# A change to a kernel

A Trainium2 kernel in raw Bass. Each change is traced through the code before it is run; then its result is given, and at the end why.

## The inputs

From the reference program:

~~~python
kernel_name = 'mk_recurrent_d1_jaxref_r2_1e5ea2'
~~~

The reference program's inputs, by name, type and shape:

~~~text
L0_attn_x: float32 [16, 1024, 512]
L0_attn_W_el: float32 [512, 24]
L0_attn_b_el: float32 [24]
L0_attn_W_le: float32 [24, 512]
L0_attn_b_le: float32 [512]
L0_ffn_router_w: float32 [8, 512]
L0_ffn_expert_weights: float32 [8, 512, 512]
~~~

## The kernel

This version passes the check below. Parts that the changes do not touch are left out, as marked.

~~~python
import math
from contextlib import ExitStack
import numpy as np
import concourse.bass as bass
from concourse import mybir
F32 = mybir.dt.float32
F16 = mybir.dt.float16
I32 = mybir.dt.int32
BF16 = mybir.dt.bfloat16
ALU = mybir.AluOpType
ACT = mybir.ActivationFunctionType
AXX = mybir.AxisListType.X
RMAX = bass.bass_isa.ReduceOp.max
P = 128
HALVES = 2
GOLAY_N, GOLAY_R = 24, 12
XS = 1024.0
CS = 16384.0
WS = 16384.0
EPS = 1e-5
# ... lines 21 to 27 stand in the diff
    n = np.arange(H)
    rows, freq, weight = [], [], []
    for odd in (0, 1):
        ks = np.arange(odd, H + 1, 2)
        for kind in (np.cos, np.sin):
            for k in ks:
                if kind is np.sin and k in (0, H):
                    continue
                rows.append(kind(2 * np.pi * ((k * n) % E) / E))
                freq.append(k / E)
                weight.append((1.0 if k in (0, H) else 2.0) / E)
    C = E // P
    table = np.asarray(rows).reshape(C, P, H).transpose(1, 0, 2).reshape(P, C * H)
# ... lines 41 to 45 left out
    return np.concatenate([table, ka, w, np.broadcast_to(slope, (P, n))], axis=1)
def pair_path(NE):
    path = []
    for head in (0, *range(NE - 1, 1, -1)):
        path += [(head, b) for b in range(1, NE if head == 0 else head)]
    return path
def routing_constants(NE, cap, TB):
    path = pair_path(NE)
    head, partner = np.asarray(path).T
    low, high = np.minimum(head, partner), np.maximum(head, partner)
    q = np.arange(len(path))
    ramp = NE - np.arange(NE)
    key = NE * (NE - low) + (NE - high)
# ... lines 59 to 63 left out
    same = np.concatenate([ramp, key, head, partner, region, carry, np.arange(P)])
    return np.concatenate([np.broadcast_to(same, (P, same.size)), lane, P * lane, own, not_before], axis=1)
def build(nc, x_in, W_el, b_el, W_le, b_le, router_w, experts, consts, out):
    B, S, E = x_in.shape
    NE = experts.shape[0]
    N = B * S
    T = N // P
    C = E // P
    H = E // 2
    CH = H // P
    Q = H // 2
    TB = U * GT
# ... lines 76 to 82 stand in the diff
    NT = NX + T
    assert NX % U == 0 and T % U == 0 and T == P
    XR = NX // U
    MR = NT // U
    TROWS = NQ * T + 2 * P
# ... lines 88 to 94 stand in the diff
    pair_slots = pair_tokens.rearrange("r (c o) -> (r c) o", o=1)
    extra_dram = nc.dram_tensor("extra_sums", (NX, P, E), F32, kind="Internal").ap()
    ctx = ExitStack()
    with ctx:
        def sb(name, shape, dt=F32):
            return ctx.enter_context(nc.sbuf_tensor(name, shape, dt))
        def sem(name):
            return ctx.enter_context(nc.semaphore(name))
        w_hi = sb("w_hi", [P, NE, C, E], F16)
        w_lo = sb("w_lo", [P, NE, C, E], F16)
        arena = sb("arena", [P, 12288])
        xbuf = sb("xbuf", [P, U, GT, E])
        xT4 = sb("xT4", [P, 2, C, GT * P])
        CW = NE + 4 * NQ + NQ * TB + P + 2 + NQ + P
        cst = sb("cst", [P, C * H + 2 * C + len(BLOCKS) + CW])
        cq_hi = sb("cq_hi", [P, 2, Q], F16)
        cq_lo = sb("cq_lo", [P, 2, Q], F16)
        c_hi = sb("c_hi", [P, CH, H], F16)
        c_lo = sb("c_lo", [P, CH, H], F16)
# ... lines 114 to 119 left out
        norm2 = sb("norm2", [P, NE])
        norm_all = sb("norm_all", [P, NE])
        wscale = sb("wscale", [P, NE, 2])
        wsc = sb("wsc", [P, 1, 2])
# ... lines 124 to 142 left out
        tok = sb("tok", [P, 2, TB], I32)
        slot = sb("slot", [P, 2, TB], I32)
# ... lines 145 to 153 left out
        trow = sb("trow", [P, 2], I32)
        tokT = sb("tokT", [P, 2, P], I32)
        tdiag = sb("tdiag", [P, 2, P], F16)
        tile_tok = sb("tile_tok", [P, NT], I32)
        tile_exp = sb("tile_exp", [1, 3, P], I32)
        gidx = sb("gidx", [P, U], I32)
        sidx = sb("sidx", [P, U], I32)
# ... lines 161 to 165 left out
        tab = cst[:, 0:C * H].rearrange("p (c h) -> p c h", c=C)
        o = C * H
        ka, kw = cst[:, o:o + C], cst[:, o + C:o + 2 * C]
        o += 2 * C
        slope_c = cst[:, o:o + len(BLOCKS)]
        o += len(BLOCKS)
        ramp = cst[:, o:o + NE]
        o += NE
        key_c, first_c, second_c, region_c = (cst[:, o + NQ * i:o + NQ * (i + 1)] for i in range(4))
        o += 4 * NQ
        carry_c = cst[:, o:o + NQ * TB]
        o += NQ * TB
        iota_c = cst[:, o:o + P]
        o += P
# ... lines 180 to 189 stand in the diff
        tabf = scr[:, 2048:3072].rearrange("p (c h) -> p c h", c=C)
        cf = scr[:, 3072:4096].rearrange("p (s k h) -> p s k h", s=2, k=CH)
        welraw = scr[:, 4096:4096 + C * GOLAY_N].rearrange("p (c n) -> p c n", c=C)
        welpm = scr[:, 4224:4224 + C * GOLAY_N].rearrange("p (c n) -> p c n", c=C)
        msb = scr[:, 4352:4352 + C * GOLAY_N].rearrange("p (c n) -> p c n", c=C)
        rtr = scr[0:NE, 4608:4608 + E]
        wle = scr[0:96, 5120:5120 + E]
        wlpm = scr[0:96, 5632:5632 + E]
        wlh = scr[0:96, 6144:6144 + E // 2].bitcast(BF16)
        wlr = scr[0:96, 6656:6656 + E]
        wlm = scr[0:96, 7168:7168 + E // 2].bitcast(BF16)
        cqf = scr[:, 7680:7680 + H].rearrange("p (s q) -> p s q", s=2)
        xb = xbuf[:, :, :, :].rearrange("p u t e -> p (u t e)")
        lg = lat[:, 0:NE]
        eq, sc, oh1, oh2, l2, ex, dl, ux = (rsc[:, i] for i in range(8))
        (m1, m2, mx1, mx2, zs, d2, e2, p1, p2, den, w1, w2, nlow, nhigh, fix, kmax, kmin,
# ... lines 206 to 212 stand in the diff
            "p (t s e) -> p t s e", s=2, e=NE)
        info_bits = info[:, :, 16:64].bitcast(BF16).rearrange("p t (g c) -> p t g c", g=3)
        def two(t, i):
            return t[:, i:i + 2 * E].rearrange("p (s e) -> p s e", s=2)
        def two16(t, i):
            return t[:, i:i + E].bitcast(F16).rearrange("p (s e) -> p s e", s=2)
        x2 = xb[:, 0:U * E].rearrange("p (s e) -> p s e", s=U)
        raw2, uv2, o2, ysb2, s2, sg2 = (two(xb, U * E + 2 * E * i) for i in range(6))
        yp2 = raw2[:, :, H:E]
        t2, z2, g2 = (two(arena, 2 * E * i) for i in range(3))
        NB = 2 * C + 1
        HB = NB * P // 2
        part_at = (6 * E, 6 * E + HB, 17 * E, 18 * E)
        turn_at = (6 * E + 2 * HB, 6 * E + 3 * HB, 19 * E, 20 * E)
        parts = [arena[:, a:a + (HB if r < 2 else E)].bitcast(F16) for r, a in enumerate(part_at)]
        facing = [arena[:, a:a + (HB if r < 2 else E)].bitcast(F16).rearrange("p (m n) -> p m n", n=P) for r, a in enumerate(turn_at)]
        hi4, lo4 = [t[:, 0:E] for t in parts], [t[:, E:2 * E] for t in parts]
        bits2 = [t[:, 2 * E:2 * E + 96].bitcast(BF16) for t in parts[0:2]]
        hl4 = [t[:, 0:2 * C].rearrange("p (v c) n -> p v c n", v=2) for t in facing]
        bT2 = [t[0:96, 2 * C].bitcast(BF16) for t in facing[0:2]]
        acc2 = two(arena, 11 * E)
        ebuf = arena[:, 13 * E:(13 + U) * E].rearrange("p (s e) -> p s e", s=U)
        v, at = {}, 0
        for name, m in (("st", 12), ("mv", 4), ("ve", 2), ("sd", 2), ("r0", 2), ("rt", 2), ("mu", 5), ("cnt", 5), ("ly", 5),
                        ("D", 1), ("wD", 1), ("a", 1), ("b", 1), ("arg", C), ("ph", C), ("s1", C), ("q1", C), ("q2", C)):
            v[name] = small[:, at:at + m]
            at += m
        v["st"] = v["st"].rearrange("p (r k) -> p r k", r=2)
        v["mv"] = v["mv"].rearrange("p (r k) -> p r k", r=2)
        def sems(names):
# ... lines 243 to 253 stand in the diff
            "norm_ready norm_red norm_root wsc_ready wpm_ready whi_ready wsum_ready wlo_ready")
        sort_init, iota_ready = sems("sort_init iota_ready")
        t1_done, t1_copied, mm1_done, latT_copied, back_done, lat_copied = sems(
            "t1_done t1_copied mm1_done latT_copied back_done lat_copied")
        stats_ready, aggr_ready, var_ready, sd_ready, newton, rstd_ready = sems(
            "stats_ready aggr_ready var_ready sd_ready newton rstd_ready")
        route_a, route_c, route_d, dx_ready, exp_ready, corr_ready, bits_copied = sems(
            "route_a route_c route_d dx_ready exp_ready corr_ready bits_copied")
        pairs_ready, rank_mm, slot_ready, scattered, info_ready, info_stored = sems(
            "pairs_ready rank_mm slot_ready scattered info_ready info_stored")
        slot_seen, latT_seen, o_seen = sems("slot_seen latT_seen o_seen")
        prep_seen = sem("prep_seen")
        wdiff_ready, wadd_ready = sems("wdiff_ready wadd_ready")
        rows_ready, rows_loaded, rows_float, exps_mm, toks_mm, diag_ready, spread_mm, tiles_ready = sems(
            "rows_ready rows_loaded rows_float exps_mm toks_mm diag_ready spread_mm tiles_ready")
        ld_x2 = [sem(f"ld_x2_{i}") for i in range(U)]
        ld_e = [sem(f"ld_e{i}") for i in range(U)]
        stored = [sem(f"stored{i}") for i in range(2)]
        extra_stored = [sem(f"extra_stored{i}") for i in range(2)]
        inf_init, gidx_ready, sidx_ready, raw_ready, uv_ready, hi_ready, split_ready = sems(
            "inf_init gidx_ready sidx_ready raw_ready uv_ready hi_ready split_ready")
        coef_mul, coef_sum, coef_ready, x_done, x_scaled, acc_init, acc_ready = sems("coef_mul coef_sum coef_ready x_done x_scaled acc_init acc_ready")
        turned = [sem(f"turned{i}") for i in range(4)]
        split_seen, bits_seen, y_seen, sum_seen = sems("split_seen bits_seen y_seen sum_seen")
        bits_in, pad_ready, e_done, t_ready, z_ready, g_ready, y_done, y_copied, s_ready, sg_ready, o_ready = sems(
            "bits_in pad_ready e_done t_ready z_ready g_ready y_done y_copied s_ready sg_ready o_ready")
        yp_ready = sem("yp_ready")
        TURN = (0, 1, 3, 5)
        block = ctx.enter_context(nc.Block())
        def after(eng, s, v):
            if isinstance(v, int) and v <= 0:
                return
            eng.wait_ge(s, v)
        def rounds(eng, count, step, head=1):
            for i in range(head):
                for k in range(U):
                    step(i, k)
            with eng.Fori(head, count - 1) as i:
# ... lines 292 to 295 left out
        def main_rounds(eng, step):
            for k in range(U):
                step(XR, k)
            with eng.Fori(XR + 1, MR - 1) as i:
# ... lines 300 to 303 left out
        def first_main(i):
            return isinstance(i, int) and i == XR
        def extra(i):
            return isinstance(i, int) and i < XR
# ... lines 308 to 315 left out
        def later_than_first(i):
            return not (isinstance(i, int) and i == 0)
        @block.sync
        def _(sp):
            sp.dma_start(x01, x_rows[0:2, :].rearrange("n e -> (n e)").partition_broadcast(P)).then_inc(ld_x01, 16)
            sp.dma_start(cst[:, :], consts).then_inc(ld_cst, 16)
            sp.dma_start(welraw, W_el.rearrange("(c p) n -> p c n", p=P)).then_inc(ld_small, 16)
            sp.dma_start(bel[:, :], b_el.partition_broadcast(P)).then_inc(ld_small, 16)
            sp.wait_ge(zeroed, 1)
            for g in range(3):
                sp.dma_start(wle[32 * g:32 * g + GOLAY_N, :], W_le).then_inc(ld_small, 16)
                sp.dma_start(wle[32 * g + GOLAY_N:32 * g + GOLAY_N + 1, :], b_le.rearrange("(a e) -> a e", a=1)).then_inc(ld_small, 16)
            sp.dma_start(rtr, router_w).then_inc(ld_router, 16)
            def load(i, k):
# ... lines 330 to 359 stand in the diff
                after(sp, x_done, n - 3)
                sp.dma_start_transpose(facing[r][:, 0:2 * C], parts[r][:, 0:2 * E]).then_inc(turned[r], 16)
            def turn_main(i, k):
                m, b = (i - XR) * U + k, k % 2
                sp.wait_ge(split_ready, i * U + k + 1)
                sp.sem_inc(split_seen, 1)
                sp.wait_ge(bits_in, m + 1)
                sp.sem_inc(bits_seen, 1)
                if first_main(i) and k < 2:
                    sp.wait_ge(x_done, NX - 4 + k + 1)
                else:
                    sp.wait_ge(y_done, m - 1)
                sp.sem_inc(y_seen, 1)
                sp.dma_start_transpose(facing[b], parts[b]).then_inc(turned[b], 16)
            def extra_sum(i, k):
                m = (i - XR) * U + k
                if not first_main(i):
                    sp.wait_ge(t_ready, m - U + 1)
                    sp.sem_inc(sum_seen, 1)
                which = sp.value_load(tile_exp[0:1, 2, bass.ds(m, 1)], min_val=0, max_val=NX - 1)
                sp.dma_start(ebuf[:, k], extra_dram[bass.ds(which, 1)].rearrange("o p e -> p (o e)")).then_inc(ld_e[k], 16)
# ... lines 381 to 386 left out
            for n in range(NX):
                if n + 3 < NX:
                    turn_extra(n + 3)
                elif n + 3 < NX + 2:
                    turn_main(*at(n // U, n % U, 3))
                sp.wait_ge(acc_ready, n + 1)
                sp.dma_start(extra_dram[n], acc2[:, n % 2]).then_inc(extra_stored[n % 2], 16)
            sp.wait_ge(tiles_ready, 3)
            for b in range(2):
                sp.wait_ge(extra_stored[b], 16 * (NX // 2))
            extra_sum(XR, 0)
            extra_sum(XR, 1)
            main_rounds(sp, step)
        @block.gpsimd
        def _(pool):
            G = nc.gpsimd
# ... lines 403 to 405 left out
                ins.then_inc(pch, 1)
                pool.wait_ge(pch, n[0])
            G.memset(wle, 0.0).then_inc(zeroed, 1)
            G.memset(wcat[:, :, :], 0.0).then_inc(zeroed, 1)
            G.memset(avg[:, :], 1.0 / E)
            G.memset(ones[:, :], 1.0).then_inc(ones_ready, 1)
            link(G.memset(ident[:, :], 0.0))
            G.affine_select(out=ident[:, :], in_=ident[:, :], compare_op=ALU.not_equal, fill=1.0, base=0,
                            pattern=[[-1, P]], channel_multiplier=1).then_inc(ident_ready, 1)
# ... lines 415 to 439 stand in the diff
                for t in range(TB):
# ... lines 441 to 453 stand in the diff
            for h in range(2):
                pool.indirect_dma_start(out=tokT[:, h], out_offset=None, in_=pair_tokens,
                                        in_offset=bass.IndirectOffsetOnAxis(ap=trow[:, h:h + 1], axis=1)).then_inc(rows_loaded, 16)
            pool.wait_ge(info_stored, 16 * R)
            def gather(k):
                tokens = bass.IndirectOffsetOnAxis(ap=gidx[:, k:k + 1], axis=0)
                pool.indirect_dma_start(out=x2[:, k], out_offset=None, in_=x_rows, in_offset=tokens,
                                        bounds_check=N - 1, oob_is_err=False).then_inc(ld_x2[k], 16)
                pool.indirect_dma_start(out=inf2[:, k], out_offset=None, in_=info_dram, in_offset=tokens,
                                        bounds_check=N - 1, oob_is_err=False).then_inc(ld_x2[k], 16)
            def scatter_out(k):
                pool.indirect_dma_start(out=out_rows, out_offset=bass.IndirectOffsetOnAxis(ap=sidx[:, k:k + 1], axis=0),
                                        in_=o2[:, k % 2], in_offset=None,
                                        bounds_check=N - 1, oob_is_err=False).then_inc(stored[k % 2], 16)
            def extra_coef(n):
                k = n % U
                pool.wait_ge(ld_x2[k], 32 * (n // U + 1))
                after(pool, x_scaled, n - U + 1)
                c = 8 + PATH[n][1]
                G.tensor_tensor(cab[:, k, 0:1], inf2[:, k, c:c + 1], tq[:, 7, n:n + 1], ALU.mult).then_inc(coef_ready, 1)
            def main_coef(i, k):
# ... lines 475 to 478 left out
                G.tensor_tensor(ctmp[:, k % 2], onehot[:, bass.ds(m, 1)].rearrange("p o s e -> p (o s) e"),
# ... lines 480 to 486 left out
            def step(i, k, last=False):
# ... lines 488 to 491 left out
                G.tensor_tensor(o2[:, b], sg2[:, b], x2[:, k], ALU.add).then_inc(o_ready, 1)
# ... lines 493 to 498 left out
                pool.sem_inc(o_seen, 1)
# ... lines 500 to 514 left out
        def _(act):
            def norm(e):
                act.wait_ge(ld_w[e % LH], 16 * (e // LH + 1))
                nc.scalar.activation(w_lo[:, e].bitcast(BF16), raw[:, e % LH], ACT.Square,
                                     accum_out=norm2[:, e:e + 1]).then_inc(norm_ready, 1)
# ... lines 520 to 524 left out
            nc.scalar.activation(v["s1"], v["arg"], ACT.Sin, scale=0.5)
            nc.scalar.activation(v["q1"], v["arg"], ACT.Sin, scale=0.25)
            nc.scalar.activation(v["q2"], v["ph"], ACT.Sin, scale=0.5).then_inc(act_setup, 1)
            norm(0)
            norm(1)
            for s in range(2):
                act.wait_ge(c_mm, s + 1)
                cps = psum[:, s].rearrange("p (k h) -> p k h", k=CH)
                last = nc.scalar.activation(cf[:, s], cps, ACT.Copy)
                if s == 1:
                    last = nc.scalar.activation(c_hi[:, :, :], cps, ACT.Copy)
                last.then_inc(c_copied, 1)
            act.wait_ge(m_mm, 1)
            nc.scalar.activation(msb, psum[:, 2, 0:C * GOLAY_N].rearrange("p (c n) -> p c n", c=C), ACT.Copy,
                                 scale=1.0 / CS).then_inc(m_copied, 1)
            act.wait_ge(rt_mm, 1)
# ... lines 541 to 550 stand in the diff
                t = (i * U + k) * GT + q
                act.wait_ge(t1_done, t + 1)
                if q == 0:
                    after(act, mm1_done, i * U + k - 1)
                nc.scalar.activation(xT4[:, k % 2, :, q * P:(q + 1) * P], psum[:, TURN[q]].rearrange("p (c n) -> p c n", c=C),
                                     ACT.Copy).then_inc(t1_copied, 1)
            def latT_copy(i, k):
                g = i * U + k
                act.wait_ge(mm1_done, g + 1)
                after(act, back_done, g - 1)
                nc.scalar.activation(latT[:, k % 2], psum[:, 2], ACT.Copy).then_inc(latT_copied, 1)
            def exps(n):
                act.wait_ge(dx_ready, n + 1)
                nc.scalar.activation(ex, dl, ACT.Exp)
                nc.scalar.activation(e2, d2, ACT.Exp).then_inc(exp_ready, 1)
            def bits_copy(n):
                act.wait_ge(corr_ready, n + 1)
                after(act, info_stored, 16 * n)
                for c in range(3):
                    last = nc.scalar.activation(info_bits[:, :, c, 0:GOLAY_N], bits.rearrange("p n t -> p t n"), ACT.Copy)
                last.then_inc(bits_copied, 1)
            def info_store(n):
# ... lines 573 to 595 stand in the diff
                    exps(i - 1)
                    bits_copy(i - 1)
# ... lines 598 to 612 stand in the diff
            rounds(act, R, step1, head=2)
# ... lines 614 to 619 stand in the diff
                act.wait_ge(ld_x2[k], 32 * (i + 1))
                act.wait_ge(turned[b], turns_before(i, k))
                nc.scalar.activation(bits2[b], inf2[:, k, 16:64].bitcast(BF16), ACT.Copy).then_inc(bits_in, 1)
            def gather_index(i, k):
                nc.scalar.activation(gidx[:, k:k + 1], tile_tok[:, bass.ds(i * U + k, 1)], ACT.Copy).then_inc(gidx_ready, 1)
            def high_part(i, k):
                n, b = i * U + k, k % 2
                act.wait_ge(uv_ready, n + 1)
                after(act, turned[ring(i, k)], turns_before(i, k))
                nc.scalar.activation(hi4[ring(i, k)], uv2[:, b], ACT.Copy, scale=inf2[:, k, 1:2]).then_inc(hi_ready, 1)
            def extra_step(n):
# ... lines 631 to 635 left out
                elif n + 3 < NX + 2:
# ... lines 637 to 639 left out
                after(act, acc_ready, n - 1)
                nc.scalar.activation(t2[:, b], psum[:, 4 + k], ACT.Copy, scale=cab[:, k, 0:1]).then_inc(x_scaled, 1)
            def step(i, k, last=False):
# ... lines 643 to 648 left out
                nc.scalar.activation(ysb2[:, b, Q:E], psum[:, 2 + b, Q:E], ACT.Copy, scale=1.0 / (XS * CS)).then_inc(y_copied, 1)
# ... lines 650 to 657 left out
                nc.scalar.activation(sidx[:, k:k + 1], tile_tok[:, bass.ds(i * U + k, 1)], ACT.Copy).then_inc(sidx_ready, 1)
# ... lines 659 to 671 left out
        def _(dve):
# ... lines 673 to 701 left out
            for r in range(2):
                last = V.tensor_scalar(junk[:, r * E:(r + 1) * E], x01[:, r * E:(r + 1) * E], v["mv"][:, r, 0:1],
                                       v["r0"][:, r:r + 1], ALU.subtract, ALU.mult)
# ... lines 705 to 715 left out
            dve.wait_ge(ld_cst, 16)
# ... lines 717 to 726 left out
            link(V.scalar_tensor_tensor(v["ph"], v["ph"], v["b"], ka, ALU.mult, ALU.subtract))
# ... lines 728 to 740 left out
            V.tensor_tensor(welpm[:, 0:CH], welraw[:, 0:CH], welraw[:, CH:C], ALU.add)
            V.tensor_tensor(welpm[:, CH:C], welraw[:, 0:CH], welraw[:, CH:C], ALU.subtract).then_inc(wel_ready, 1)
            V.tensor_scalar(bel[:, :], bel[:, :], -1.0, None, ALU.mult)
            V.tensor_tensor(wlr[:, 0:H], wle[:, 0:H], wle[:, H:E], ALU.add)
            link(V.tensor_tensor(wlpm[:, H:E], wle[:, 0:H], wle[:, H:E], ALU.subtract))
            V.tensor_tensor(wlpm[:, 0:Q], wlr[:, 0:Q], wlr[:, Q:H], ALU.add)
            link(V.tensor_tensor(wlpm[:, Q:H], wlr[:, 0:Q], wlr[:, Q:H], ALU.subtract))
# ... lines 748 to 750 left out
            link(V.scalar_tensor_tensor(wlr, wlpm, half, wlh, ALU.mult, ALU.subtract))
# ... lines 752 to 754 left out
            V.tensor_tensor(wle3[64:96], wlr[64:96], wlm[64:96], ALU.subtract).then_inc(wle_ready, 1)
            dve.wait_ge(c_copied, 1)
            V.tensor_tensor(cqf[:, 0], cf[:, 0, 0, 0:Q], cf[:, 0, 0, Q:H], ALU.add)
            link(V.tensor_tensor(cqf[:, 1], cf[:, 0, 0, 0:Q], cf[:, 0, 0, Q:H], ALU.subtract))
            link(V.tensor_scalar(cq_hi[:, :, :], cqf, 0.5, None, ALU.mult))
            V.scalar_tensor_tensor(cq_lo[:, :, :], cqf, 0.5, cq_hi[:, :, :], ALU.mult, ALU.subtract).then_inc(c_lo_ready, 1)
            dve.wait_ge(c_copied, 2)
            V.tensor_tensor(c_lo[:, :, :], psum[:, 1].rearrange("p (k h) -> p k h", k=CH), c_hi[:, :, :],
                            ALU.subtract).then_inc(c_lo_ready, 1)
# ... lines 764 to 768 left out
            dve.wait_ge(zeroed, 2)
            V.tensor_tensor(wcat[:, 0:CH, NE:NL], msb[:, 0:CH], msb[:, CH:C], ALU.add)
            V.tensor_tensor(wcat[:, CH:C, NE:NL], msb[:, 0:CH], msb[:, CH:C], ALU.subtract).then_inc(wcat_raw, 1)
            dve.wait_ge(wmean_mm, 1)
            V.tensor_tensor(wcat[:, :, 0:NL], wcat[:, :, 0:NL], psum[:, 4, 0:NL].unsqueeze(1).broadcast_to([P, C, NL]),
                            ALU.subtract).then_inc(wcat_ready, 1)
            def scales():
                dve.wait_ge(norm_root, 1)
                link(V.tensor_scalar(norm_all[:, :], norm_all[:, :], 1e-18, None, ALU.max))
                link(V.reciprocal(wscale[:, :, 0], norm_all[:, :]))
                V.tensor_scalar(unscale[:, :], norm_all[:, :], 0.5 / (XS * WS), None, ALU.mult)
                V.tensor_scalar(wscale[:, :, 1], wscale[:, :, 0], WS / 2, None, ALU.mult)
                link(V.tensor_scalar(wscale[:, :, 0], wscale[:, :, 0], WS, None, ALU.mult))
# ... lines 782 to 791 stand in the diff
            def stat(i, k, q):
                if q == 0:
                    dve.wait_ge(ld_x[k], 16 * (i + 1))
                ins = V.bn_stats(st6[:, k * GT + q], xbuf[:, k, q])
                if q == GT - 1:
                    ins.then_inc(stats_ready, 1)
            def deviations(i):
                dve.wait_ge(stats_ready, U * (i + 1))
                V.tensor_copy(rt1[:, 3], st6[:, :, 0])
                for t in range(TB):
# ... lines 802 to 833 left out
            def choose(n, beside=NONE):
# ... lines 835 to 840 left out
                after(dve, bits_copied, n)
# ... lines 842 to 854 left out
                V.tensor_tensor(dl, lg, each(m1, NE), ALU.subtract)
                lk(V.tensor_reduce(m2, over(l2), AXX, ALU.max), beside[6])
                V.tensor_tensor(d2, m2, m1, ALU.subtract).then_inc(dx_ready, 1)
# ... lines 858 to 865 left out
            def weigh(n, beside=NONE):
# ... lines 867 to 869 left out
                after(dve, info_stored, 16 * n)
# ... lines 871 to 885 left out
            def place(n, buf=0, beside=NONE):
# ... lines 887 to 892 left out
                lk(V.tensor_tensor_scan(ranks.rearrange("p q t -> p (q t)"), carry_c, psum[:, 7, 0:NQ * TB], 0.0,
                                        ALU.mult, ALU.add), beside[1])
                V.tensor_copy(used[:, :], ranks[:, :, TB - 1])
                lk(V.tensor_tensor(slots[:, :, :], within, ranks[:, :, :], ALU.add), beside[2])
                lk(V.tensor_tensor(slots[:, :, :], slots[:, :, :], pairs[:, :, :], ALU.mult), beside[3])
                lk(V.tensor_reduce(slotf, over(slots), AXX, ALU.add))
                if not buf:
                    after(dve, scattered, 16 * TB * n)
                V.tensor_copy(tok[:, buf, :], tokf[:, :])
                V.tensor_copy(slot[:, buf, :], slotf).then_inc(slot_ready, 1)
# ... lines 903 to 915 stand in the diff
                    deviations(i)
# ... lines 917 to 932 stand in the diff
                tile()
            rounds(dve, R, step1, head=2)
            choose(R - 1)
            place(R - 1, 1)
            weigh(R - 1)
            count, end, start, tile_of, base, within, before, live, again = (tq[:, c] for c in range(9))
            dve.wait_ge(slot_ready, R)
            V.memset(tvals[:, 0, 0], 1.0)
            V.memset(tcmp[:, NQ:NQ + 1], 0.0)
            V.memset(before, 0.0)
            V.memset(again[:, 0:1], 0.0)
            link(V.tensor_tensor(count, used[:, :], region_c, ALU.subtract))
            link(V.tensor_tensor_scan(end, tvals[:, 0, 0], count, 0.0, ALU.mult, ALU.add))
            link(V.tensor_tensor(start, end, count, ALU.subtract))
            V.tensor_scalar(tcmp[:, 0:NQ], start, base_c, None, ALU.is_le)
            link(V.tensor_scalar(tile_of, start, 1.0 / P, -(P - 1) / (2.0 * P), ALU.mult, ALU.add))
            V.tensor_tensor(tone[:, :], tcmp[:, 0:NQ], tcmp[:, 1:NQ + 1], ALU.subtract)
            link(V.tensor_scalar(tile_of, tile_of, 12582912.0, None, ALU.add))
            V.tensor_tensor(tvals[:, 0, 0], region_c, start, ALU.subtract)
            link(V.tensor_scalar(tile_of, tile_of, 12582912.0, None, ALU.subtract))
# ... lines 953 to 956 left out
            V.tensor_tensor(tvals[:, 1, 2], end, base, ALU.subtract)
            link(V.tensor_tensor(within, start, base, ALU.subtract))
            V.tensor_tensor(tvals[:, 1, 0], region_c, within, ALU.subtract)
# ... lines 960 to 968 left out
            high = NE - 1
            for head in range(NE - 1, 1, -1):
                V.tensor_copy(before[:, high:high + head - 1], end[:, low:low + head - 1])
                low, high = high, high + head - 1
            V.tensor_tensor(again[:, 1:NQ], tile_of[:, 1:NQ], tile_of[:, 0:NQ - 1], ALU.is_equal)
            V.tensor_scalar(to_tile[:, 0, 0:NX], tile_of, lane_c, None, ALU.is_equal)
            V.tensor_scalar(to_tile[:, 1, 0:NX], tile_of, tsel[:, 1, 3:4], None, ALU.is_equal)
            V.tensor_copy(to_tile[:, 0, NX:NT], ident[:, :])
            V.tensor_scalar(to_tile[:, 1, NX:NT], iota_c, tsel[:, 1, 3:4], None, ALU.is_equal)
            V.tensor_tensor(tend[:, :], tsel[:, 0, 1:2], base_c, ALU.subtract)
            V.tensor_scalar(tdiag[:, 0], ident[:, :], tsel[:, 0, 2:3], None, ALU.mult)
            link(V.tensor_scalar(tdiag[:, 1], ident[:, :], tsel[:, 0, 3:4], None, ALU.mult))
            V.tensor_tensor(live, before, base, ALU.is_le)
# ... lines 982 to 987 stand in the diff
            V.memset(acc2[:, 1], 0.0).then_inc(acc_init, 1)
            dve.wait_ge(exps_mm, 1)
            V.tensor_copy(tile_exp[:, :, :], psum[0:1, 1, 0:3 * P].rearrange("o (v t) -> o v t", v=3)).then_inc(tiles_ready, 1)
            dve.wait_ge(spread_mm, 1)
            V.tensor_tensor(onehot, psum[:, 3, 0:2 * P].rearrange("p (s t) -> p t s", s=2).unsqueeze(3).broadcast_to([P, T, 2, NE]),
                            iota_c[:, 0:NE].unsqueeze(1).unsqueeze(1).broadcast_to([P, T, 2, NE]),
                            ALU.is_equal).then_inc(tiles_ready, 1)
            dve.wait_ge(rows_loaded, 32)
            link(V.tensor_copy(tokTf[:, :, :], tokT[:, :, :]))
# ... lines 997 to 1001 left out
            def halves_of(i, k):
                n, b = i * U + k, k % 2
                dve.wait_ge(ld_x2[k], 32 * (i + 1))
                after(dve, hi_ready, n - 1)
                V.tensor_tensor(raw2[:, b, 0:H], x2[:, k, 0:H], x2[:, k, H:E], ALU.add).then_inc(raw_ready, 1)
                V.tensor_tensor(uv2[:, b, H:E], x2[:, k, 0:H], x2[:, k, H:E], ALU.subtract)
                dve.wait_ge(raw_ready, n + 1)
                V.scalar_tensor_tensor(uv2[:, b, 0:Q], raw2[:, b, 0:Q], inf2[:, k, 0:1], raw2[:, b, Q:H], ALU.subtract, ALU.add)
                V.tensor_tensor(uv2[:, b, Q:H], raw2[:, b, 0:Q], raw2[:, b, Q:H], ALU.subtract).then_inc(uv_ready, 1)
            def low_part(i, k):
                n, b = i * U + k, k % 2
                dve.wait_ge(hi_ready, n + 1)
                after(dve, turned[ring(i, k)], turns_before(i, k))
                V.scalar_tensor_tensor(lo4[ring(i, k)], uv2[:, b], inf2[:, k, 1:2], hi4[ring(i, k)], ALU.mult,
                                       ALU.subtract).then_inc(split_ready, 1)
# ... lines 1017 to 1022 left out
            def extra_step(n):
# ... lines 1024 to 1028 left out
                after(dve, extra_stored[b], 16 * (n // 2))
                dve.wait_ge(acc_init, 1)
                after(dve, acc_ready, n)
# ... lines 1032 to 1035 left out
            def step(i, k, last=False):
# ... lines 1037 to 1056 left out
                for part, sign in enumerate((ALU.add, ALU.subtract)):
# ... lines 1058 to 1061 left out
                for part, sign in enumerate((ALU.add, ALU.subtract)):
# ... lines 1063 to 1070 left out
            V.memset(parts[0][:, 2 * E + 96:2 * E + P], 0.0)
            V.memset(parts[1][:, 2 * E + 96:2 * E + P], 0.0).then_inc(pad_ready, 1)
# ... lines 1073 to 1082 left out
        def _(pe):
            mm = nc.tensor.matmul
            pe.wait_ge(ident_ready, 2)
# ... lines 1086 to 1090 left out
            for s in range(2):
                for ih in range(CH):
                    for kc in range(CH):
                        last = nc.tensor.matmul(psum[:, s, ih * H:(ih + 1) * H], tabf[:, 2 * s + kc, ih * P:(ih + 1) * P],
                                                tab[:, 2 * s + kc], start=(kc == 0), stop=(kc == CH - 1))
                last.then_inc(c_mm, 1)
            pe.wait_ge(wel_ready, 1)
            for s in range(2):
                pe.wait_ge(c_copied, s + 1)
                for ih in range(CH):
                    m = 2 * s + ih
                    for kc in range(CH):
                        last = nc.tensor.matmul(psum[:, 2, m * GOLAY_N:(m + 1) * GOLAY_N], cf[:, s, kc, ih * P:(ih + 1) * P],
                                                welpm[:, 2 * s + kc], start=(kc == 0), stop=(kc == CH - 1))
            last.then_inc(m_mm, 1)
            pe.wait_ge(wcat_raw, 1)
            pe.wait_ge(ones_ready, 1)
# ... lines 1108 to 1112 left out
            def turn(i, k, q):
# ... lines 1114 to 1116 left out
                after(pe, t1_copied, t - GT + 1)
# ... lines 1118 to 1120 left out
            def logits(i, k):
                g = i * U + k
                pe.wait_ge(t1_copied, GT * (g + 1))
                after(pe, latT_copied, g)
                for c in range(C):
                    last = mm(psum[:, 2], wcat[:, c], xT4[:, k % 2, c], start=(c == 0), stop=(c == C - 1))
                last.then_inc(mm1_done, 1)
            def turn_back(i, k):
                pe.wait_ge(latT_copied, i * U + k + 1)
                after(pe, lat_copied, i)
                pe.sem_inc(latT_seen, 1)
# ... lines 1132 to 1157 left out
            rounds(pe, R, step1)
            rank(R - 1)
# ... lines 1160 to 1171 left out
            pe.wait_ge(wsum_ready, NE)
            pe.wait_ge(wlo_ready, NE)
            def expert(ps, r, e):
                hi, lo = hl4[r][:, 0], hl4[r][:, 1]
                for c in range(C):
                    wh = w_hi[:, bass.ds(e, 1), c].rearrange("p o n -> p (o n)")
                    wl = w_lo[:, bass.ds(e, 1), c].rearrange("p o n -> p (o n)")
                    mm(ps, hi[:, c], wh, start=(c == 0), stop=False)
                    mm(ps, hi[:, c], wl, start=False, stop=False)
                    end = mm(ps, lo[:, c], wh, start=False, stop=(c == C - 1))
                return end
            def extra_step(n):
                k = n % U
                after(pe, x_scaled, n - U + 1)
                pe.wait_ge(turned[k], turns_before(n // U, k) + 16)
                expert(psum[:, 4 + k], k, PATH[n][1]).then_inc(x_done, 1)
            def step(i, k, last=False):
                m, b = (i - XR) * U + k, k % 2
                which = [pe.value_load(tile_exp[0:1, c, bass.ds(m, 1)], min_val=0, max_val=NE - 1) for c in range(2)]
                hi, lo = hl4[b][:, 0], hl4[b][:, 1]
# ... lines 1192 to 1206 left out
                for c in range(C):
# ... lines 1208 to 1211 left out
                    mm(ys, hi[:, c], fh, start=False, stop=False)
                    mm(ys, hi[:, c], fl, start=False, stop=False)
                    end = mm(ys, lo[:, c], fh, start=False, stop=(c == C - 1))
# ... lines 1215 to 1220 left out
def kernel(**inputs):
# ... lines 1222 to 1230 left out
    experts = arrays["in_L0_ffn_expert_weights"].shape[0]
    table = np.ascontiguousarray(np.concatenate([fourier_constants(shape[-1]), routing_constants(
        experts, shape[0] * shape[1], U * GT)], axis=1), dtype=np.float32)
    arrays["in_consts"] = table
    args.append(nc.dram_tensor("in_consts", table.shape, F32, kind="ExternalInput").ap())
# ... lines 1236 to 1239 left out
~~~

## The check

Each version is built for the chip and then run in the instruction-level simulator with its race detector on. The run must end, and the outputs must be finite and agree with the reference within bounds. A version can fail by a data race, a semaphore race, a deadlock, NaN or inf, wrong values, a read of memory that it has not written, or a refusal by the build. The simulator fills memory that was never written with NaN and refuses most reads of bytes that still belong to an earlier tile.

## Change 1, to the kernel above

~~~diff
--- before.py
+++ after.py
@@ -21,7 +21,6 @@
 INFO_W = 64
 GT = 4
 U = 4
-FAR = 1 << 20
 BLOCKS = (2, 4, 8, 16, 32)
 def fourier_constants(E):
     H = E // 2
@@ -76,7 +75,7 @@
     R = T // TB
     assert R == NE and Q == P
     NL = NE + GOLAY_N
-    LH = 4
+    LH = 2
     NQ = NE * (NE - 1) // 2
     PATH = pair_path(NE)
     NX = NQ
@@ -88,7 +87,6 @@
     x_rows = x_in.rearrange("b s e -> (b s) e")
     out_rows = out.rearrange("b s e -> (b s) e")
     x_tiles = x_rows.rearrange("(t p) e -> p t e", p=P)
-    expert_rows = experts.rearrange("e (c p) n -> p e c n", p=P)
     info_dram = nc.dram_tensor("token_info", (N, INFO_W), F32, kind="Internal").ap()
     info_tiles = info_dram.rearrange("(t p) w -> p t w", p=P)
     pair_tokens = nc.dram_tensor("pair_tokens", (TROWS, P), I32, kind="Internal").ap()
@@ -180,10 +178,9 @@
         lane_c, base_c, own_c = cst[:, o:o + 1], cst[:, o + 1:o + 2], cst[:, o + 2:o + 2 + NQ]
         o += 2 + NQ
         nbefore_c = cst[:, o:o + P]
-        raw = arena[:, 0:8192].rearrange("p (s c e) -> p s c e", s=LH, c=C)
         diff = arena[:, 0:NE * CH * E].rearrange("p (s c e) -> p s c e", s=NE, c=CH)
-        prep = arena[:, 8192:8192 + C * E].rearrange("p (c e) -> p c e", c=C)
-        quart = arena[:, 10240:10240 + 2 * CH * E].rearrange("p (s c e) -> p s c e", s=2, c=CH)
+        raw = arena[:, NE * CH * E:NE * CH * E + LH * C * E].rearrange("p (s c e) -> p s c e", s=LH, c=C)
+        quart = w_lo[:, :, :, :].rearrange("p s c e -> p (s c e)").bitcast(F32).rearrange("p (s c e) -> p s c e", s=NE, c=CH)
         scr = w_hi[:, :, :, :].rearrange("p s c e -> p (s c e)").bitcast(F32)
         x01 = scr[:, 0:1024]
         junk = scr[:, 1024:2048]
@@ -206,7 +203,6 @@
          slotf) = (rsm[:, i] for i in range(18))
         oh12, ux12 = rsc[:, 2:4], rsc[:, 6:8]
         p12, w12 = (rsm[:, i:i + 2] for i in (7, 10))
-        far = xT4[:, :, :, :].rearrange("p b c n -> p (b c n)").bitcast(I32)[:, 0:TROWS]
         tokTf = latT[:, 0, 0:2 * P].rearrange("p (h t) -> p h t", h=2)
         to_tile = latT[:, 1, 0:2 * NT].rearrange("p (h t) -> p h t", h=2)
         onehot = xT4[:, :, :, :].rearrange("p b c n -> p (b c n)")[:, 0:T * 2 * NE].rearrange(
@@ -243,11 +239,9 @@
             return [sem(x) for x in names.split()]
         ld_x01, ld_cst, ld_small, ld_router = sems("ld_x01 ld_cst ld_small ld_router")
         ld_w = [sem(f"ld_w{i}") for i in range(LH)]
-        ld_prep = sem("ld_prep")
         ld_x = [sem(f"ld_x{i}") for i in range(U)]
         dch, pch, d_ready, act_setup, filt_ready = sems("vector_chain pool_chain d_ready act_setup filt_ready")
-        ident_ready, ones_ready, info_init, zeroed, far_ready, far_stored = sems(
-            "ident_ready ones_ready info_init zeroed far_ready far_stored")
+        ident_ready, ones_ready, info_init, zeroed = sems("ident_ready ones_ready info_init zeroed")
         c_mm, c_copied, c_lo_ready, m_mm, wel_ready, m_copied, rt_mm, wcat_raw, wmean_mm, wcat_ready, wle_ready = sems(
             "c_mm c_copied c_lo_ready m_mm wel_ready m_copied rt_mm wcat_raw wmean_mm wcat_ready wle_ready")
         norm_ready, norm_red, norm_root, wsc_ready, wpm_ready, whi_ready, wsum_ready, wlo_ready = sems(
@@ -330,30 +324,24 @@
                 after(sp, t1_done, GT * ((i - 1) * U + k + 1))
                 after(sp, stats_ready, (i - 1) * U + k + 1)
                 sp.dma_start(xbuf[:, k], x_tiles[:, bass.ds((i * U + k) * GT, GT), :]).then_inc(ld_x[k], 16)
-            def load_for_norm(e):
+            def load_expert(e):
+                after(sp, wpm_ready, e - LH + 1)
                 after(sp, norm_ready, e - LH + 1)
                 sp.dma_start(raw[:, e % LH], experts[e].rearrange("(c p) o -> p c o", p=P)).then_inc(ld_w[e % LH], 16)
-            def load_expert(e):
-                after(sp, wpm_ready, e)
-                sp.dma_start(prep, expert_rows[:, bass.ds(e, 1)].rearrange("p o c n -> p (o c) n")).then_inc(ld_prep, 16)
-            load_for_norm(0)
-            load_for_norm(1)
+            load_expert(0)
+            load_expert(1)
             load(0, 0)
-            sp.wait_ge(far_ready, 1)
-            sp.dma_start(pair_tokens.rearrange("(p r) c -> p (r c)", p=P), far).then_inc(far_stored, 16)
             load(0, 1)
-            for e in range(2, NE):
-                load_for_norm(e)
-                if e < U:
-                    load(0, e)
-            load_expert(0)
+            load_expert(2)
+            load(0, 2)
+            load(0, 3)
+            load_expert(3)
             for k in range(U):
                 load(1, k)
-            load_expert(1)
+                load_expert(U + k)
             with sp.Fori(2, R) as i:
                 for k in range(U):
                     load(i, k)
-                load_expert(i)
             def turn_extra(n):
                 r = n % 4
                 sp.wait_ge(split_ready, n + 1)
@@ -415,25 +403,19 @@
             pool.wait_ge(ident_ready, 1)
             G.tensor_copy(ident_b[:, :], ident[:, :])
             G.tensor_copy(ident_h[:, :], ident[:, :]).then_inc(ident_ready, 1)
-            G.memset(far, FAR).then_inc(far_ready, 1)
             G.iota(tok[:, 1, :], pattern=[[P, TB]], base=-P * TB, channel_multiplier=1).then_inc(iota_ready, 1)
             link(G.memset(info[:, :, :], 0.0))
             G.memset(info_bits[:, :, :, GOLAY_N:GOLAY_N + 1], 1.0).then_inc(info_init, 1)
-            pool.wait_ge(norm_ready, NE)
-            G.partition_all_reduce(norm_all[:, :], norm2[:, :], P, RMAX).then_inc(norm_red, 1)
-            def halves(e, buf=0):
-                h2 = quart[:, buf]
-                if not isinstance(e, int):
-                    pool.wait_ge(wsum_ready, e)
-                pool.wait_ge(ld_prep, 16 * (e + 1))
-                pool.sem_inc(prep_seen, 1)
-                G.tensor_tensor(diff[:, bass.ds(e, 1)].rearrange("p o c n -> p (o c) n"), prep[:, 0:CH], prep[:, CH:C],
-                                ALU.subtract).then_inc(wdiff_ready, 1)
+            def halves(e):
+                w = raw[:, e % LH]
+                pool.wait_ge(ld_w[e % LH], 16 * (e // LH + 1))
+                G.tensor_tensor(diff[:, e], w[:, 0:CH], w[:, CH:C], ALU.subtract).then_inc(wdiff_ready, 1)
                 pool.wait_ge(wdiff_ready, e + 1)
-                G.tensor_tensor(prep[:, 0:CH], prep[:, 0:CH], prep[:, CH:C], ALU.add).then_inc(wadd_ready, 1)
+                pool.wait_ge(norm_ready, e + 1)
+                G.tensor_tensor(w[:, 0:CH], w[:, 0:CH], w[:, CH:C], ALU.add).then_inc(wadd_ready, 1)
                 pool.wait_ge(wadd_ready, e + 1)
-                G.tensor_tensor(h2[:, 0], prep[:, 0], prep[:, 1], ALU.add)
-                G.tensor_tensor(h2[:, 1], prep[:, 0], prep[:, 1], ALU.subtract).then_inc(wpm_ready, 1)
+                G.tensor_tensor(quart[:, e, 0], w[:, 0], w[:, 1], ALU.add)
+                G.tensor_tensor(quart[:, e, 1], w[:, 0], w[:, 1], ALU.subtract).then_inc(wpm_ready, 1)
             def scatter(i, buf=0):
                 pool.wait_ge(slot_ready, i + 1)
                 pool.sem_inc(slot_seen, 1)
@@ -441,13 +423,13 @@
                     pool.indirect_dma_start(
                         out=pair_slots, out_offset=bass.IndirectOffsetOnAxis(ap=slot[:, buf, t:t + 1], axis=0),
                         in_=tok[:, buf, t:t + 1], in_offset=None).then_inc(scattered, 16)
-            halves(0)
-            halves(1, 1)
-            pool.wait_ge(far_stored, 16)
-            with pool.Fori(0, R - 2) as i:
+            for e in range(NE - 1):
+                halves(e)
+            pool.wait_ge(norm_ready, NE)
+            G.partition_all_reduce(norm_all[:, :], norm2[:, :], P, RMAX).then_inc(norm_red, 1)
+            halves(NE - 1)
+            with pool.Fori(0, R - 1) as i:
                 scatter(i)
-                halves(i + 2)
-            scatter(R - 2)
             scatter(R - 1, 1)
             pool.wait_ge(scattered, 16 * T)
             pool.wait_ge(rows_ready, 1)
@@ -541,10 +523,10 @@
             nc.scalar.activation(wcat[:, :, 0:NE], psum[:, 3, 0:C * NE].rearrange("p (c n) -> p c n", c=C),
                                  ACT.Copy).then_inc(m_copied, 1)
             norm(2)
-            norm(3)
-            def high(e, scale, buf=0):
+            def high(e, scale):
                 parts = w_hi[:, bass.ds(e, 1)].rearrange("p o c n -> p (o c) n")
-                nc.scalar.activation(parts[:, 0:CH], quart[:, buf], ACT.Copy, scale=scale[:, 1:2])
+                nc.scalar.activation(parts[:, 0:CH], quart[:, bass.ds(e, 1)].rearrange("p o c n -> p (o c) n"), ACT.Copy,
+                                     scale=scale[:, 1:2])
                 nc.scalar.activation(parts[:, CH:C], diff[:, bass.ds(e, 1)].rearrange("p o c n -> p (o c) n"), ACT.Copy,
                                      scale=scale[:, 0:1]).then_inc(whi_ready, 1)
             def turn_copy(i, k, q):
@@ -573,23 +555,21 @@
                 act.wait_ge(info_ready, n + 1)
                 act.wait_ge(bits_copied, n + 1)
                 act.dma_start(info_tiles[:, bass.ds(n * TB, TB), :], info[:, :, :]).then_inc(info_stored, 16)
+            NORM_AT = [(0, 1), (0, 2), (0, 3), (1, 0), (1, 2)]
             def step1(i, k, last=False):
                 ahead = not (last and k + 1 >= U)
                 later = later_than_first(i)
-                second = isinstance(i, int) and i == 1
+                head = isinstance(i, int) and i < 2
                 if ahead:
                     turn_copy(*at(i, k, 1), 0)
                     turn_copy(*at(i, k, 1), 1)
-                if later and k == 3:
-                    act.wait_ge(wpm_ready, i + 1)
-                    act.wait_ge(wsc_ready, i)
                 latT_copy(i, k)
                 if ahead:
                     turn_copy(*at(i, k, 1), 2)
                     turn_copy(*at(i, k, 1), 3)
-                if not later:
-                    norm(LH + k)
-                if second and k == 0:
+                if head and (i, k) in NORM_AT:
+                    norm(3 + NORM_AT.index((i, k)))
+                if head and (i, k) == (1, 3):
                     act.wait_ge(norm_red, 1)
                     nc.scalar.activation(norm_all[:, :], norm_all[:, :], ACT.Sqrt).then_inc(norm_root, 1)
                 if later and k == 1:
@@ -598,15 +578,12 @@
                 if k == 2:
                     act.wait_ge(var_ready, i + 1)
                     nc.scalar.activation(rt1[:, 1], rt1[:, 0], ACT.Sqrt).then_inc(sd_ready, 1)
-                if later and not second and k == 0:
+                if not head and k == 0:
                     info_store(i - 2)
-                if later and k == 3:
-                    if second:
-                        high(0, wscale[:, 0])
-                        high(1, wscale[:, 1], 1)
-                    else:
-                        high(i, wsc[:, 0])
-            act.wait_ge(far_stored, 16)
+                if not head and k == 3:
+                    act.wait_ge(wpm_ready, NE)
+                    act.wait_ge(wsc_ready, i)
+                    high(i - 2, wsc[:, 0])
             act.wait_ge(info_init, 1)
             for q in range(GT):
                 turn_copy(0, 0, q)
@@ -614,6 +591,8 @@
             info_store(R - 2)
             exps(R - 1)
             bits_copy(R - 1)
+            high(NE - 2, wscale[:, NE - 2])
+            high(NE - 1, wscale[:, NE - 1])
             info_store(R - 1)
             def bits_part(i, k):
                 b = k % 2
@@ -782,10 +761,11 @@
                 dve.sem_inc(wsc_ready, 1)
             def scale_of(e):
                 V.tensor_copy(wsc[:, :, :], wscale[:, bass.ds(e, 1), :]).then_inc(wsc_ready, 1)
-            def low_sums(e, scale, buf=0):
+            def low_sums(e, scale):
                 lo, hi = (t[:, bass.ds(e, 1), 0:CH].rearrange("p o c n -> p (o c) n") for t in (w_lo, w_hi))
                 dve.wait_ge(whi_ready, e + 1)
-                V.scalar_tensor_tensor(lo, quart[:, buf], scale[:, 1:2], hi, ALU.mult, ALU.subtract).then_inc(wsum_ready, 1)
+                V.scalar_tensor_tensor(lo, quart[:, bass.ds(e, 1)].rearrange("p o c n -> p (o c) n"), scale[:, 1:2], hi, ALU.mult,
+                                       ALU.subtract).then_inc(wsum_ready, 1)
             def low_differences(e):
                 V.scalar_tensor_tensor(w_lo[:, e, CH:C], diff[:, e], wscale[:, e, 0:1], w_hi[:, e, CH:C], ALU.mult,
                                        ALU.subtract).then_inc(wlo_ready, 1)
@@ -903,13 +883,11 @@
             def step1(i, k, last=False):
                 later = later_than_first(i)
                 if later and k == 0:
-                    if isinstance(i, int) and i == 1:
-                        scales()
                     choose(i - 1, beside=tiles_of(i, 1) + tiles_of(i, 2) + tiles_of(i, 3))
                 following = NONE if last else tiles_of(i + 1, 0)
                 if k == 1:
-                    if later and not (isinstance(i, int) and i == 1):
-                        scale_of(i)
+                    if not (isinstance(i, int) and i < 2):
+                        scale_of(i - 2)
                     if not later:
                         for tile in tiles_of(i, 1) + tiles_of(i, 2) + tiles_of(i, 3):
                             tile()
@@ -917,16 +895,15 @@
                 if later and k == 2:
                     place(i - 1, beside=following)
                 if k == 3:
+                    if isinstance(i, int) and i == 1:
+                        scales()
                     if later:
                         weigh(i - 1, beside=newton_steps(i))
                     else:
                         for step in following + newton_steps(i):
                             step()
-                    if isinstance(i, int) and i == 1:
-                        low_sums(0, wscale[:, 0])
-                        low_sums(1, wscale[:, 1], 1)
-                    elif later:
-                        low_sums(i, wsc[:, 0])
+                    if not (isinstance(i, int) and i < 2):
+                        low_sums(i - 2, wsc[:, 0])
             dve.wait_ge(sort_init, 1)
             dve.wait_ge(info_init, 1)
             for tile in tiles_of(0, 0):
@@ -982,6 +959,9 @@
             link(V.tensor_tensor(count, to_tile[:, 0, 0:NX], iota_c[:, 0:NX], ALU.mult))
             V.tensor_reduce(tslot[:, :], count, AXX, ALU.max).then_inc(diag_ready, 1)
             link(V.scalar_tensor_tensor(live, within, 0.0, live, ALU.is_gt, ALU.mult))
+            low_sums(NE - 2, wscale[:, NE - 2])
+            low_sums(NE - 1, wscale[:, NE - 1])
+            dve.wait_ge(wsum_ready, NE)
             for e in range(NE):
                 low_differences(e)
             dve.wait_ge(wlo_ready, NE)
~~~

### Trace

1. Hunks in order.
 - `FAR` and `expert_rows` go; `LH` 4→2.
 - `raw` moves in `arena`; `prep` goes; `quart` becomes an fp32 view of `w_lo`; `far` (on `xT4`) goes.
 - `ld_prep`, `far_ready`, `far_stored` go.
 - SP: each expert is loaded once, interleaved with `load`.
 - Pool: the FAR fill goes; `halves` works on `raw`; the all-reduce comes after `halves(6)`; the scatter loop is `Fori(0, R - 1)`.
 - ACT: norms 3 to 7 follow `NORM_AT`; `high` runs two rounds later, with 6 and 7 in the tail.
 - DVE: `scales` moves to (1,3); `scale_of` and `low_sums` use `i - 2`; two `low_sums` join the tail.

2. Sizes. `C*H` spans 1024 in `scr`, so C=4, H=256, E=512, CH=2. `Q == P` holds. TB=16, T=128, so R=NE=8 and NQ=NX=28.
 `diff` is 8*2*512 = 8192 floats, [0, 8192). `raw` starts at 8192 and takes 2*4*512 = 4096, ending at 12288, exactly the arena. `w_lo` has 16384 fp16 = 8192 fp32 per partition, and `quart` needs 8*2*512 = 8192. Each `quart[e]` covers exactly the 4096 bytes of `w_lo[e]`.

3. Does norm scratch collide with `quart`? `norm(e)` writes `w_lo[:, e].bitcast(BF16)`. Pool runs `pool.wait_ge(norm_ready, e + 1)` before its in-place add, and writes `quart[:, e, ...]` after it. No other norm touches slot e. That wait also keeps the add off bytes the Square still reads, and `wdiff_ready` keeps it after the difference.

4. `raw` reuse. `load_expert(e)` waits for `wpm_ready` and `norm_ready` at e-1. For e=2 both are 1: halves and norm of expert 0 are done. For e=7 both are 6, covering expert 5, the last owner of slot 1. The earlier `ld_w` waiters have passed by then, so the new +16 cannot disturb them. Pool's unsignalled `quart[e,0]` op precedes the signalled one, and each core takes Pool work in order.

5. Is there a cycle through SP's order?
 - `load_expert(2)` needs norm(0) and halves(0), which need no x tile. `load_expert(3)` needs norm(1) and halves(1).
 - `load(1,0)` needs `t1_done` 4 and `stats_ready` 1, from tile group (0,0). `load_expert(4)` then needs norm(2), issued before the rounds.
 - ACT (0,1) runs norm(3), whose load is already behind it. ACT (0,2) runs norm(4), needing `load_expert(4)`: no DVE progress beyond the first stat.
 - `load_expert(5)` needs norm(3), `load_expert(6)` norm(4), `load_expert(7)` norm(5) at (0,3). `load(1,3)` thus needs nothing later than ACT (0,2), so DVE's tiles beside `choose(0)` get their data. norm(6) at (1,0) sits behind `load(1,2)`, which needs `stats_ready` 3, a round 0 stat.
 - norm(7) at (1,2) needs `load_expert(7)`, behind `load(1,3)` with its 16 and 4.
 No cycle here.

6. The norm chain. Pool does halves(0..6), waits `norm_ready` 8, reduces, then does halves(7). halves(6) needs norm(6) from (1,0). ACT waits `norm_red` at (1,3), after norm(7), and signals `norm_root`. DVE's `scales()` at (1,3) waits for it. ACT's other (1,3) work needs `load(2,0)`, which waits for t1_done 20 and stats_ready 5, available by then. `place(0)` precedes `scales` and does not use the scales. PE's lines around `rank` are left out.

7. Scale counts. `scales` adds one to `wsc_ready`; `scale_of(0)` in round 2 makes it 2. ACT waits for i=2, then runs `high(0, wsc)`. In round 7 it is 7 and `high(5)` runs. Overwriting `wsc` at round i, k=1 follows `low_sums(i-3)`, which waited for ACT's `whi_ready`. Tail calls 6 and 7 read `wscale`, already complete. `whi_ready` reaches 8 and `wsum_ready` 8.
 The first `high` waits `wpm_ready` NE=8; halves(7) precedes Pool's scatter loop and needs no scatter, so this closes.

8. In-place `low_sums`: it writes fp16 into the first 2048 bytes of `w_lo[e]` while reading fp32 `quart[e]` over 4096. Element j is read at byte 4j and written at 2j, so a write only lands on values already read. The VectorE page of the Trainium skill warns about overlap under the two-port mode, but that splits one source over both ports; here two tensors and fp32 are streamed. `dve.wait_ge(whi_ready, e + 1)` puts ACT's reading of `quart[e]` first. `low_differences` overwrites the second half only after `wsum_ready` NE.

9. Tail order. ACT's `high(6)` follows `bits_copy(7)`, whose `corr_ready` 8 comes from `choose(7)`, before DVE's tail. `info_store(7)` follows, with nothing in DVE's tail sums needing it. The first visible phase-two arena write, the `acc2` memset, stands after `dve.wait_ge(wlo_ready, NE)`. `ebuf` loads wait `tiles_ready` 3, and the `hi4` writes wait `uv_ready` from later DVE code.

10. Scatter loop: i = 0..6, then `scatter(7, 1)`; eight calls of 16 give `scattered` 16*128, what `16 * T` asks.

11. The lost FAR fill. `pair_tokens` now holds only scattered slots, and the `tokT` gathers read 128 elements from arbitrary offsets, so they pass region ends and reach unwritten DRAM. Does anything depend on FAR? `to_tile[:, 0, NX:NT]` is the identity and `to_tile[:, 1, NX:NT]` is `iota_c == tsel[:, 1, 3:4]`, so several rows appear to be combined into one tile's token list. If they are summed, FAR in a foreign lane would spoil a token, so the passing kernel would have to mask lanes; `tend`, `within` and `tvals[:, 1, 2] = end - base` have the form of lane bounds. The masking lines after `link(V.tensor_copy(tokTf...))` are left out, so this is inference. The buffer is I32: any fill pattern converts to a finite float, and a zero mask removes it. A strict checker on unwritten DRAM would still object; that risk remains.

12. Waits tied to the fill: `far` lived in `xT4`, so ACT's `far_stored` wait before `turn_copy` loses its reason. Pool's wait before the scatter ordered two DRAM writers, one now gone. No printed line still names either semaphore.

13. Weighing. The buffers tile exactly, the load and norm chain has no cycle, and counts agree. The riskiest new access is the gather of never-written `pair_tokens` slots, closed only by the integer type and the lane bounds implied by `tend`. Next is `quart` over `w_lo`, closed by `pool.wait_ge(norm_ready, e + 1)` and the `whi_ready` wait. Forecast: it should pass, with an unwritten read as the main alternative.

Verdict before the run: it passes the check (chance of passing: 73 in 100).

### Result

The version read memory that it had not written, or went out of bounds.

~~~text
RuntimeError: Attempt to read data for DRAM tensor pair_tokens accessed memory that's partially uninitialized
~~~

## Trying a fix

Step 11 names the risk that the message confirms: DRAM tensor `pair_tokens` is partially uninitialized when the `tokT` gathers read it. Dropping the `FAR` fill did this. The repair restores the fill and both `far_stored` waits, and keeps the single expert loads and the new `quart`.

~~~diff
--- before.py
+++ after.py
@@ -22,4 +22,5 @@
 GT = 4
 U = 4
+FAR = 1 << 20
 BLOCKS = (2, 4, 8, 16, 32)
 def fourier_constants(E):
@@ -204,4 +205,5 @@
         oh12, ux12 = rsc[:, 2:4], rsc[:, 6:8]
         p12, w12 = (rsm[:, i:i + 2] for i in (7, 10))
+        far = xT4[:, :, :, :].rearrange("p b c n -> p (b c n)").bitcast(I32)[:, 0:TROWS]
         tokTf = latT[:, 0, 0:2 * P].rearrange("p (h t) -> p h t", h=2)
         to_tile = latT[:, 1, 0:2 * NT].rearrange("p (h t) -> p h t", h=2)
@@ -242,5 +244,6 @@
         ld_x = [sem(f"ld_x{i}") for i in range(U)]
         dch, pch, d_ready, act_setup, filt_ready = sems("vector_chain pool_chain d_ready act_setup filt_ready")
-        ident_ready, ones_ready, info_init, zeroed = sems("ident_ready ones_ready info_init zeroed")
+        ident_ready, ones_ready, info_init, zeroed, far_ready, far_stored = sems(
+            "ident_ready ones_ready info_init zeroed far_ready far_stored")
         c_mm, c_copied, c_lo_ready, m_mm, wel_ready, m_copied, rt_mm, wcat_raw, wmean_mm, wcat_ready, wle_ready = sems(
             "c_mm c_copied c_lo_ready m_mm wel_ready m_copied rt_mm wcat_raw wmean_mm wcat_ready wle_ready")
@@ -332,4 +335,6 @@
             load_expert(1)
             load(0, 0)
+            sp.wait_ge(far_ready, 1)
+            sp.dma_start(pair_tokens.rearrange("(p r) c -> p (r c)", p=P), far).then_inc(far_stored, 16)
             load(0, 1)
             load_expert(2)
@@ -404,4 +409,5 @@
             G.tensor_copy(ident_b[:, :], ident[:, :])
             G.tensor_copy(ident_h[:, :], ident[:, :]).then_inc(ident_ready, 1)
+            G.memset(far, FAR).then_inc(far_ready, 1)
             G.iota(tok[:, 1, :], pattern=[[P, TB]], base=-P * TB, channel_multiplier=1).then_inc(iota_ready, 1)
             link(G.memset(info[:, :, :], 0.0))
@@ -429,4 +435,5 @@
             G.partition_all_reduce(norm_all[:, :], norm2[:, :], P, RMAX).then_inc(norm_red, 1)
             halves(NE - 1)
+            pool.wait_ge(far_stored, 16)
             with pool.Fori(0, R - 1) as i:
                 scatter(i)
@@ -585,4 +592,5 @@
                     act.wait_ge(wsc_ready, i)
                     high(i - 2, wsc[:, 0])
+            act.wait_ge(far_stored, 16)
             act.wait_ge(info_init, 1)
             for q in range(GT):
~~~

The fill writes 128 rows of 3840 words, the whole of `pair_tokens`, from a view that fits the 4096 words of `xT4`. Pool's wait puts it before every scatter, and ACT's wait keeps `xT4` intact until it is read. Pool sets `far_ready` before `halves`, so SP gains no visible cycle. The remaining risk is a fault after the gathers that the first error hid, such as a race or wrong weights; a pass is likelier. Chance of passing: 86 in 100.

The patched version passed the check.

The run confirms that with the whole table filled before the scatters, the check meets no unwritten read and no second fault; the patched version was not run on a chip. The patch cures the fault. It gives up part of the change: the `FAR` fill returns, and ACT's first `turn_copy` again waits for it because the fill uses `xT4`.

## Why change 1 failed

The check refuses this version's read of memory it has not written, whatever is later done with the value. Before the change, the fill covered every slot, and Pool's wait on `far_stored` kept the scatters behind it. The run does not show what a chip would return for the unwritten words. Whether every pattern is harmless rests on masking lines left out, so harm there is unclear.

The trace in hindsight. Step 11 found the place and the mechanism: the gathers "pass region ends and reach unwritten DRAM". It then argued about values, "any fill pattern converts to a finite float, and a zero mask removes it", and left the checker as a "risk". A later mask cannot undo a read already made, and an integer dtype does not exempt one.

Counting would have pointed to the failure. The scatters store at most 128*128 = 16384 of the table's 3840*128 = 491520 words. The two gathers fetch 2*128 runs of 128 words, 32768 in all, so unless runs overlap some fetched words were never written. Step 13 repeats the error by calling the gather "closed only by the integer type and the lane bounds". Step 11's reasoning on values is not tested by the patched version, which writes `FAR` again.

Step 12 is right for the failing version: with the fill gone, its waits had nothing left to order. They return in the patched version together with the fill.

Step 8's in-place `low_sums` is kept by the patched version, and the check met no fault there. That run was not on a chip, so the step's point about the two ports rests on the VectorE page of the Trainium skill, by which the two-port mode needs both read ports for a single source tensor, while `low_sums` reads two.

To carry over. When a change removes a buffer's initial fill, compare the words the remaining writers cover before each later read with the words that read fetches; under a check that refuses unwritten reads, masking the values afterwards does not help.
